# A change to a kernel

A Trainium2 kernel in raw Bass. Each change is traced through the code before it is run; then its result is given, and at the end why.

## The inputs

From the reference program:

~~~python
kernel_name = 'mk_xattn_ffn_d1_seqx_r4_c6fb13'
~~~

The reference program's inputs, by name, type and shape:

~~~text
x: float32 [4, 512, 256]
ctx_1024: float32 [4, 1024, 256]
L0_xattn_Wq: float32 [256, 256]
L0_xattn_bq: float32 [256]
L0_xattn_Wo: float32 [256, 256]
L0_xattn_bo: float32 [256]
L0_ffn_wg1: float32 [256, 64]
L0_ffn_bg1: float32 [64]
L0_ffn_wg2: float32 [64, 40]
L0_ffn_bg2: float32 [40]
L0_ffn_We: float32 [20, 256, 256]
L0_ffn_be: float32 [20, 256]
~~~

## The kernel

This version passes the check below. Parts that the changes do not touch are left out, as marked.

~~~python
from contextlib import ExitStack
import concourse.bass as bass
from concourse import mybir
ALU = mybir.AluOpType
ACT = mybir.ActivationFunctionType
AX_X = mybir.AxisListType.X
F32 = mybir.dt.float32
F32R = mybir.dt.float32r
U32 = mybir.dt.uint32
P = 128
B, L, S, D = 4, 512, 1024, 256
H = 16
E = D // H
KC = D // P
NX = 20
HID = D // 4
GH = 4
NG = H // GH
LT = L // P
ST = S // P
NT = B * LT
SCALE = float(E) ** -0.5
EPS = 1e-5
VW = E + 1
PAIRS = NX // 2
PER_GROUP = GH * S // (2 * KC * 2 * D)
LOADS = 8
RAW = 3
Q_SLABS = (0, 0, 1)
K_SLABS = (0, 1, 0)
MROW = 3 * E
HI, LO = 0, 1
TERMS = [(a, w, k) for a, w in ((HI, HI), (LO, HI), (HI, LO)) for k in range(KC)]
def wait(eng, sem, value):
    if not isinstance(value, int) or value > 0:
        eng.wait_ge(sem, value)
def mixed_kernel(nc, x, ctx_in, wq, bq, wo, bo, wg1, bg1, wg2, bg2, we, be, out):
    q_parts = nc.dram_tensor("q_parts", [B, 2, NG, GH, E, L], F32, kind="Internal").ap()
    k_parts = nc.dram_tensor("k_parts", [B, 2, NG, GH, E, S], F32, kind="Internal").ap()
    attn_rows = nc.dram_tensor("attn_rows", [B, L, D], F32, kind="Internal").ap()
    v_parts = nc.dram_tensor("v_parts", [B, NG, P, ST, GH * VW], F32, kind="Internal").ap()
    with ExitStack() as whole:
        def kept(name, shape, dt):
            return whole.enter_context(nc.sbuf_tensor(name, shape, dt))
        psum = whole.enter_context(nc.psum_tensor("psum", [P, 8, 512], F32))
        ident = kept("ident", [P, P], F32)
        wo_t = kept("wo_t", [P, 2, KC, D], F32R)
        wg1_t = kept("wg1_t", [P, 2, KC, P], F32R)
        w_t = kept("w_t", [P, PAIRS, 2, KC, 2 * D], F32R)
        k_stack = w_t[:, 0:NG * PER_GROUP].rearrange("p n a k d -> p (n a k d)").rearrange(
            "p (g j s) -> p g j s", g=NG, j=GH)
        v_stack = w_t[:, NG * PER_GROUP:PAIRS].rearrange("p n a k d -> p (n a k d)")[
            :, 0:NG * ST * GH * VW].bitcast(F32).rearrange("p (g t v) -> p g t v", g=NG, t=ST)
        q_stack = kept("q_stack", [P, NG, GH, L], F32R)
        zero_rows = kept("zero_rows", [2, L], F32)
        stack_loaded = [whole.enter_context(nc.semaphore(f"stack_loaded{g}")) for g in range(NG)]
        def load_stack(sp, b, g):
            for r, part in enumerate(Q_SLABS):
                sp.dma_start(q_stack[r * E:(r + 1) * E, g, :, :].bitcast(F32),
                             q_parts[b, part, g].rearrange("j e l -> e j l")).then_inc(stack_loaded[g], 16)
            for r, part in enumerate(K_SLABS):
                sp.dma_start(k_stack[r * E:(r + 1) * E, g, :, :].bitcast(F32),
                             k_parts[b, part, g].rearrange("j e s -> e j s")).then_inc(stack_loaded[g], 16)
            sp.dma_start(q_stack[MROW:MROW + 2, g, :, :].bitcast(F32),
                         zero_rows[:].unsqueeze(1).to_broadcast([2, GH, L])).then_inc(stack_loaded[g], 16)
            sp.dma_start(v_stack[:, g, :, :], v_parts[b, g]).then_inc(stack_loaded[g], 16)
        project(nc, psum, ident, wo_t, wg1_t, q_stack, k_stack, zero_rows, load_stack,
                x, ctx_in, wq, bq, wo, wg1, q_parts, k_parts, v_parts)
        attend_and_feed(nc, psum, ident, wo_t, wg1_t, w_t, q_stack, k_stack, v_stack, stack_loaded, load_stack,
                        attn_rows, x, bo, bg1, wg2, bg2, we, be, out)
def load_pair(sp, we, w_raw, raw_loaded, p):
    for i in range(2):
        sp.dma_start(w_raw[:, p % RAW, :, i, :], we[2 * p + i].rearrange("(k p) o -> p k o", p=P)).then_inc(
            raw_loaded[p % RAW], 16)
def project(nc, psum, ident, wo_t, wg1_t, q_stack, k_stack, zero_rows, load_stack,
            x, ctx_in, wq, bq, wo, wg1, q_parts, k_parts, v_parts):
    TILES = LT
    CH = S // L
    CHUNKS = CH + 1
    NTR = CHUNKS * KC
    TURNED = (0, 6, 0)
    PROJ, VALS = 2, (4, 6)
    with ExitStack() as ctx:
        def sb(name, shape, dt):
            return ctx.enter_context(nc.sbuf_tensor(name, shape, dt))
        def sem(name):
            return ctx.enter_context(nc.semaphore(name))
        w_nat = sb("w_nat", [P, 2, KC, D], F32)
        g_nat = sb("g_nat", [P, KC, P], F32)
        wq_t = sb("wq_t", [P, 2, KC, D], F32R)
        bq_col = sb("bq_col", [P, KC], F32)
        x_in = sb("x_in", [P, TILES, D], F32)
        c_in = [sb(f"c_in{i}", [P, TILES, D], F32) for i in range(CH)]
        stats = sb("stats", [P, TILES, 6], F32)
        mean_gap = sb("mean_gap", [P, TILES], F32)
        squares = sb("squares", [P, TILES], F32)
        gap_square = sb("gap_square", [P, TILES], F32)
        mean = sb("mean", [P, TILES], F32)
        var = sb("var", [P, TILES], F32)
        var_eps = sb("var_eps", [P, TILES], F32)
        minus_half = sb("minus_half", [P, TILES], F32)
        rstd = sb("rstd", [P, TILES], F32)
        one_row = sb("one_row", [2, P], F32)
        tok_t = [sb(f"tok_t{n}", [P, 2, KC, L], F32R) for n in range(CHUNKS)]
        k_full = [[sb(f"k_full{i}{c}", [P, L], F32) for c in range(KC)] for i in range(CH)]
        stage = [[sb(f"stage{n}{c}", [P, 2, L], F32R) for c in range(KC)] for n in range(CHUNKS)]
        v_stage = [sb(f"v_stage{i}", [P, NG, TILES, GH * VW], F32) for i in range(CH)]
        wq_loaded = sem("wq_loaded")
        consts_loaded = sem("consts_loaded")
        g_zeroed = sem("g_zeroed")
        g_loaded = sem("g_loaded")
        ident_zeroed = sem("ident_zeroed")
        ident_ready = sem("ident_ready")
        filled = sem("filled")
        cleared = sem("cleared")
        ones_set = sem("ones_set")
        wt_done = sem("wt_done")
        wt_hi = sem("wt_hi")
        wt_lo = sem("wt_lo")
        x_loaded = sem("x_loaded")
        c_loaded = [sem(f"c_loaded{i}") for i in range(CH)]
        stats_done = sem("stats_done")
        gap_done = sem("gap_done")
        squares_done = sem("squares_done")
        mean_ready = sem("mean_ready")
        square_done = sem("square_done")
        var_done = sem("var_done")
        eps_added = sem("eps_added")
        rstd_ready = sem("rstd_ready")
        norm_ready = sem("norm_ready")
        tok_done = sem("tok_done")
        tok_hi = sem("tok_hi")
        tok_lo = sem("tok_lo")
        proj_done = sem("proj_done")
        k_ready = sem("k_ready")
        proj_hi = sem("proj_hi")
        proj_lo = sem("proj_lo")
        stored = [[sem(f"stored{n}{c}") for c in range(KC)] for n in range(CHUNKS)]
        v_done = sem("v_done")
        v_ready = sem("v_ready")
        v_stored = [sem(f"v_stored{i}") for i in range(CH)]
        block = ctx.enter_context(nc.Block())
        @block.sync
        def _(sp):
            sp.dma_start(w_nat[:, 0], wq.rearrange("(c p) i -> p c i", p=P)).then_inc(wq_loaded, 16)
            sp.dma_start(bq_col[:], bq.rearrange("(c p) -> p c", p=P),
                         allow_slow_non_contiguous=True).then_inc(consts_loaded, 16)
            sp.dma_start(w_nat[:, 1], wo.rearrange("(c p) i -> p c i", p=P)).then_inc(consts_loaded, 16)
            sp.wait_ge(g_zeroed, 1)
            sp.dma_start(g_nat[:, :, 0:HID], wg1.rearrange("(k p) h -> p k h", p=P)).then_inc(g_loaded, 16)
            def store_parts(b, n):
                for c in range(KC):
                    sp.wait_ge(proj_lo, NTR * b + KC * n + c + 1)
                    for part in range(2):
                        src = stage[n][c][:, part, :].bitcast(F32)
                        rows = slice(c * P, (c + 1) * P)
                        if n == CH:
                            dst = q_parts[b, part].rearrange("g j e l -> (g j e) l")[rows, :]
                        else:
                            dst = k_parts[b, part].rearrange("g j e l -> (g j e) l")[rows, n * L:(n + 1) * L]
                        sp.dma_start(dst, src).then_inc(stored[n][c], 16)
            def store_values(b, i):
                sp.wait_ge(v_ready, 2 * TILES * b + TILES * (i + 1))
                dst = v_parts[b, :, :, i * TILES:(i + 1) * TILES, :].rearrange("g p t v -> p g t v")
                sp.dma_start(dst, v_stage[i][:]).then_inc(v_stored[i], 16)
            def batch(b):
                for i in range(CH):
                    store_parts(b, i)
                    store_values(b, i)
                store_parts(b, CH)
            def all_stored(batches):
                for n in range(CHUNKS):
                    for c in range(KC):
                        sp.wait_ge(stored[n][c], 2 * 16 * batches)
                for i in range(CH):
                    sp.wait_ge(v_stored[i], 16 * batches)
            batch(0)
            sp.wait_ge(cleared, 4)
            sp.dma_start(k_stack[MROW:MROW + 2].rearrange("p g j s -> p (g j s)").rearrange(
                "p (n l) -> p n l", l=P).bitcast(F32), one_row[:].unsqueeze(1).to_broadcast([2, NG * GH * S // P, P])
            ).then_inc(ones_set, 16)
            all_stored(1)
            load_stack(sp, 0, 0)
            with sp.Fori(1, B - 1) as b:
                batch(b)
            batch(B - 1)
            sp.wait_ge(ones_set, 16)
            all_stored(B)
        @block.gpsimd
        def _(pool):
            nc.gpsimd.memset(ident[:], 0.0).then_inc(ident_zeroed, 1)
            nc.gpsimd.memset(g_nat[:], 0.0).then_inc(g_zeroed, 1)
            pool.wait_ge(ident_zeroed, 1)
            nc.gpsimd.affine_select(out=ident[:], in_=ident[:], compare_op=ALU.not_equal, fill=1.0, base=0,
                                    pattern=[[-1, P]], channel_multiplier=1).then_inc(ident_ready, 1)
            nc.gpsimd.memset(minus_half[:], -0.5).then_inc(filled, 1)
            for i in range(CH):
                nc.gpsimd.memset(v_stage[i][:], 1.0).then_inc(filled, 1)
            pool.wait_ge(filled, 1)
            def batch(b):
                pool.wait_ge(eps_added, b + 1)
                nc.gpsimd.tensor_tensor(rstd[:], var_eps[:], minus_half[:], ALU.pow).then_inc(rstd_ready, 1)
            nc.gpsimd.memset(zero_rows[:], 0.0).then_inc(cleared, 1)
            nc.gpsimd.memset(one_row[:], 1.0).then_inc(cleared, 1)
            nc.gpsimd.memset(q_stack[:].bitcast(F32), 0.0).then_inc(cleared, 1)
            batch(0)
            nc.gpsimd.memset(k_stack[:].bitcast(F32), 0.0).then_inc(cleared, 1)
            with pool.Fori(1, B) as b:
                batch(b)
        @block.vector
        def _(dve):
            def split_weights(n, dst):
                dve.wait_ge(wt_hi, n + 1)
                src = psum[:, 2 + n, :].rearrange("p (k o) -> p k o", k=KC)
                nc.vector.tensor_tensor(dst[:, LO], src, dst[:, HI].bitcast(F32), ALU.subtract).then_inc(wt_lo, 1)
            def split_tok(b, n):
                for k in range(KC):
                    dve.wait_ge(tok_hi, NTR * b + KC * n + k + 1)
                    nc.vector.tensor_tensor(tok_t[n][:, LO, k, :], psum[:, TURNED[n] + k, :],
                                            tok_t[n][:, HI, k, :].bitcast(F32), ALU.subtract).then_inc(tok_lo, 1)
            def split_proj(b, n):
                for c in range(KC):
                    dve.wait_ge(proj_hi, NTR * b + KC * n + c + 1)
                    if n < CH:
                        nc.vector.tensor_tensor(stage[n][c][:, LO, :], k_full[n][c][:],
                                                stage[n][c][:, HI, :].bitcast(F32), ALU.subtract).then_inc(proj_lo, 1)
                    else:
                        nc.vector.scalar_tensor_tensor(
                            out=stage[n][c][:, LO, :], in0=psum[:, PROJ + c, :], scalar=bq_col[:, c:c + 1],
                            in1=stage[n][c][:, HI, :].bitcast(F32), op0=ALU.add, op1=ALU.subtract).then_inc(proj_lo, 1)
            def take_values(b, i):
                wait(dve, v_stored[i], 16 * b)
                for t in range(TILES):
                    dve.wait_ge(v_done, 2 * CH * b + 2 * i + t // 2 + 1)
                    dst = v_stage[i][:, :, t, :].rearrange("p g (j v) -> p g j v", j=GH)[:, :, :, 0:E]
                    src = psum[:, VALS[i] + t // 2, (t % 2) * D:(t % 2 + 1) * D]
                    nc.vector.tensor_copy(dst, src.rearrange("p (g j e) -> p g j e", g=NG, j=GH)).then_inc(v_ready, 1)
            def layer_norm(b):
                dve.wait_ge(x_loaded, 16 * (b + 1))
                for t in range(TILES):
                    nc.vector.bn_stats(stats[:, t, :], x_in[:, t, :]).then_inc(stats_done, 1)
                dve.wait_ge(stats_done, TILES * (b + 1))
                nc.vector.tensor_tensor(mean_gap[:], stats[:, :, 1], stats[:, :, 4], ALU.subtract).then_inc(gap_done, 1)
                nc.vector.tensor_tensor(squares[:], stats[:, :, 2], stats[:, :, 5], ALU.add).then_inc(squares_done, 1)
                dve.wait_ge(gap_done, b + 1)
                nc.vector.scalar_tensor_tensor(out=mean[:], in0=mean_gap[:], scalar=-0.5, in1=stats[:, :, 1],
                                               op0=ALU.mult, op1=ALU.add).then_inc(mean_ready, 1)
                nc.vector.scalar_tensor_tensor(out=gap_square[:], in0=mean_gap[:], scalar=0.25, in1=mean_gap[:],
                                               op0=ALU.mult, op1=ALU.mult).then_inc(square_done, 1)
                dve.wait_ge(squares_done, b + 1)
                dve.wait_ge(square_done, b + 1)
                nc.vector.scalar_tensor_tensor(out=var[:], in0=squares[:], scalar=1.0 / D, in1=gap_square[:],
                                               op0=ALU.mult, op1=ALU.add).then_inc(var_done, 1)
# ... lines 254 to 260 left out
            def batch(b, first):
                split_tok(b, 0)
                if not first:
                    split_proj(b - 1, 2)
                split_tok(b, 1)
                layer_norm(b)
                split_proj(b, 0)
                split_proj(b, 1)
                split_tok(b, 2)
                take_values(b, 0)
                take_values(b, 1)
            split_weights(0, wq_t)
            dve.wait_ge(consts_loaded, 32)
            dve.wait_ge(filled, CHUNKS)
            batch(0, True)
            with dve.Fori(1, B) as b:
                batch(b, False)
            split_proj(B - 1, 2)
            split_weights(1, wo_t)
            dve.wait_ge(wt_hi, 3)
            nc.vector.tensor_tensor(wg1_t[:, LO], g_nat[:], wg1_t[:, HI].bitcast(F32),
                                    ALU.subtract).then_inc(wt_lo, 1)
        @block.scalar
        def _(act):
            def load_tokens(b, n):
                src = x[b] if n == CH else ctx_in[b, n * L:(n + 1) * L, :]
                dst, done = (x_in, x_loaded) if n == CH else (c_in[n], c_loaded[n])
                act.dma_start(dst[:], src.rearrange("(t p) d -> p t d", p=P)).then_inc(done, 16)
            def round_weights(n, dst):
                act.wait_ge(wt_done, n + 1)
                src = psum[:, 2 + n, :].rearrange("p (k o) -> p k o", k=KC)
                nc.scalar.activation(dst[:, HI], src, ACT.Copy).then_inc(wt_hi, 1)
            def round_tok(b, n, last):
                for k in range(KC):
                    act.wait_ge(tok_done, NTR * b + KC * n + k + 1)
                    nc.scalar.activation(tok_t[n][:, HI, k, :], psum[:, TURNED[n] + k, :], ACT.Copy).then_inc(tok_hi, 1)
                if not last:
                    load_tokens(b + 1, n)
            def round_proj(b, n):
                for c in range(KC):
                    act.wait_ge(proj_done, NTR * b + KC * n + c + 1)
                    if n < CH:
                        wait(act, v_done, 2 * (CH * (b - 1) + n + 1))
                        wait(act, proj_lo, NTR * (b - 1) + KC * n + c + 1)
                        nc.scalar.activation(k_full[n][c][:], psum[:, PROJ + c, :], ACT.Identity,
                                             bias=bq_col[:, c:c + 1]).then_inc(k_ready, 1)
                for c in range(KC):
                    wait(act, stored[n][c], 2 * 16 * b)
                    if n < CH:
                        act.wait_ge(k_ready, KC * (CH * b + n) + c + 1)
                        nc.scalar.activation(stage[n][c][:, HI, :], k_full[n][c][:], ACT.Copy).then_inc(proj_hi, 1)
                    else:
                        nc.scalar.activation(stage[n][c][:, HI, :], psum[:, PROJ + c, :], ACT.Identity,
                                             bias=bq_col[:, c:c + 1]).then_inc(proj_hi, 1)
            def batch(b, first, last):
                round_tok(b, 0, last)
                if not first:
                    round_proj(b - 1, 2)
                round_tok(b, 1, last)
                round_proj(b, 0)
                round_proj(b, 1)
                round_tok(b, 2, last)
            for n in range(CHUNKS):
                load_tokens(0, n)
            round_weights(0, wq_t)
            act.wait_ge(consts_loaded, 32)
            batch(0, True, False)
            with act.Fori(1, B - 1) as b:
                batch(b, False, False)
            batch(B - 1, False, True)
            round_proj(B - 1, 2)
            round_weights(1, wo_t)
            act.wait_ge(g_loaded, 16)
            nc.scalar.activation(wg1_t[:, HI], g_nat[:], ACT.Copy).then_inc(wt_hi, 1)
        @block.tensor
        def _(pe):
            def turn_weights(n):
                for k in range(KC):
                    for c in range(KC):
                        last = nc.tensor.transpose(psum[:, 2 + n, k * D + c * P:k * D + (c + 1) * P],
                                                   w_nat[:, n, c, k * P:(k + 1) * P], ident[:])
                last.then_inc(wt_done, 1)
            def turn_tokens(b, n):
                if n == CH:
                    pe.wait_ge(norm_ready, TILES * (b + 1))
                    src = x_in
                    pe.wait_ge(tok_lo, NTR * b + KC)
                else:
                    pe.wait_ge(c_loaded[n], 16 * (b + 1))
                    src = c_in[n]
                    wait(pe, tok_lo, NTR * b)
                    if n == 1:
                        wait(pe, v_ready, TILES * CH * b)
                for k in range(KC):
                    for t in range(TILES):
                        last = nc.tensor.transpose(psum[:, TURNED[n] + k, t * P:(t + 1) * P],
                                                   src[:, t, k * P:(k + 1) * P], ident[:])
                    last.then_inc(tok_done, 1)
            def projections(b, n):
                pe.wait_ge(tok_lo, NTR * b + KC * (n + 1))
                for c in range(KC):
                    if n == 0:
                        wait(pe, proj_lo, NTR * b - KC + c + 1)
                    else:
                        pe.wait_ge(k_ready, KC * (CH * b + n - 1) + c + 1)
                    for m, (a, w, k) in enumerate(TERMS):
                        last = nc.tensor.matmul(psum[:, PROJ + c, :], wq_t[:, w, k, c * P:(c + 1) * P],
                                                tok_t[n][:, a, k, :], start=(m == 0), stop=(m == len(TERMS) - 1))
                    last.then_inc(proj_done, 1)
            def values(b, i):
                pe.wait_ge(k_ready, KC * (CH * b + i + 1))
                for pr in range(2):
                    wait(pe, v_ready, TILES * (CH * (b - 1) + i) + 2 * (pr + 1))
                    for t in (2 * pr, 2 * pr + 1):
                        for c in range(KC):
                            at = (t % 2) * D + c * P
                            last = nc.tensor.transpose(psum[:, VALS[i] + pr, at:at + P],
                                                       k_full[i][c][:, t * P:(t + 1) * P], ident[:])
                    last.then_inc(v_done, 1)
            def batch(b, first):
                turn_tokens(b, 0)
                if not first:
                    projections(b - 1, 2)
                turn_tokens(b, 1)
                projections(b, 0)
                projections(b, 1)
                turn_tokens(b, 2)
                values(b, 0)
                values(b, 1)
            pe.wait_ge(ident_ready, 1)
            pe.wait_ge(wq_loaded, 16)
            turn_weights(0)
            pe.wait_ge(wt_lo, 1)
            batch(0, True)
            with pe.Fori(1, B) as b:
                batch(b, False)
            projections(B - 1, 2)
            pe.wait_ge(consts_loaded, 32)
            pe.wait_ge(proj_lo, NTR * B)
            turn_weights(1)
def attend_and_feed(nc, psum, ident, wo_t, wg1_t, w_t, q_stack, k_stack, v_stack, stack_loaded, load_stack,
                    attn_rows, x, bo, bg1, wg2, bg2, we, be, out):
    ITEMS = LT * GH * 2
    PB = 2
    LAG = 1
    TOP = 8
    EXPERT, TURNED, LOGITS = 0, 4, 5
    SUMS, FIRST_SUMS = (6, 7), (6, 5)
    PER = 2 * LT
    with ExitStack() as ctx:
        def sb(name, shape, dt):
            return ctx.enter_context(nc.sbuf_tensor(name, shape, dt))
        def sem(name):
            return ctx.enter_context(nc.semaphore(name))
        probs = sb("probs", [P, PB, GH, L], F32)
        max_part = sb("max_part", [P, 2, GH, LT, 2], F32)
        neg_max = sb("neg_max", [P, GH, LT], F32)
        max_split = sb("max_split", [P, 2, GH, LT], F32R)
        max_rows = sb("max_rows", [2 * GH * LT, P], F32)
        o_raw = sb("o_raw", [P, L], F32)
        recip = sb("recip", [P, LT, GH], F32)
        attn_out = sb("attn_out", [P, 2, GH, LT, E], F32)
        w_raw = sb("w_raw", [P, RAW, KC, 2, D], F32)
        total = sb("total", [P, NT, D], F32)
        attn = [q_stack[:, 1, 2 * i:2 * i + 2].rearrange("p j l -> p (j l)").bitcast(F32).rearrange(
            "p (t d) -> p t d", t=LT) for i in range(2)]
        x_again = sb("x_again", [P, LT, D], F32)
        x_bias = sb("x_bias", [P, LT, D], F32)
        attn_t = sb("attn_t", [P, 2, KC, L], F32R)
        x2_norm = sb("x2_norm", [P, LT, D], F32)
        x2_t = [sb("x2_t", [P, 2, KC, L], F32R), q_stack[:, 0].rearrange("p (a k) l -> p a k l", a=2)]
        hidden = sb("hidden", [HID, L], F32)
        bo_row = sb("bo_row", [P, D], F32)
        bg1_col = sb("bg1_col", [HID, 1], F32)
        wg2_sb = sb("wg2_sb", [HID, NX], F32)
        bg2_row = sb("bg2_row", [P, NX], F32)
        be_sb = sb("be_sb", [NX, D], F32)
        stats2 = sb("stats2", [P, LT, 6], F32)
        moments2 = sb("moments2", [P, LT, 2], F32)
        var2 = sb("var2", [P, LT], F32)
        minus_half2 = sb("minus_half2", [P, LT], F32)
        rstd2 = sb("rstd2", [P, LT], F32)
        iota_x = sb("iota_x", [P, NX], F32)
        logits = sb("logits", [P, LT, NX], F32)
        shifted = sb("shifted", [P, LT, NX], F32)
        neg_top = sb("neg_top", [P, LT], F32)
        exps = sb("exps", [P, LT, NX], F32)
        exp_sum = sb("exp_sum", [P, LT], F32)
        sum_inv = sb("sum_inv", [P, LT], F32)
        route_probs = sb("route_probs", [P, LT, NX], F32)
        top = sb("top", [P, LT, TOP], F32)
        top_at = sb("top_at", [P, LT, TOP], U32)
        top_at_f = sb("top_at_f", [P, LT, 2], F32)
        picked = sb("picked", [P, 2, LT, NX], F32)
        gates = sb("gates", [P, 2, LT, NX], F32)
        gates_t = o_raw[0:NX]
        scores_done = sem("scores_done")
        scores_read = sem("scores_read")
        max_ready = sem("max_ready")
        hi_ready = sem("hi_ready")
        split_ready = sem("split_ready")
        max_turned = sem("max_turned")
        max_copied = sem("max_copied")
        max_placed = sem("max_placed")
        keyed_done = sem("keyed_done")
        exp_done = sem("exp_done")
        out_done = sem("out_done")
        out_copied = sem("out_copied")
        out_turned = sem("out_turned")
        recip_ready = sem("recip_ready")
        out_ready = sem("out_ready")
        attn_stored = [sem(f"attn_stored{i}") for i in range(2)]
        raw_loaded = [sem(f"raw_loaded{i}") for i in range(RAW)]
        small_loaded = sem("small_loaded")
        bo_loaded = sem("bo_loaded")
        consts_ready = sem("consts_ready")
        x_loaded = sem("x2_loaded")
        attn_loaded = [sem(f"attn_loaded{i}") for i in range(2)]
        bias_added = sem("bias_added")
        w_hi = sem("w_hi")
        w_lo = sem("w_lo")
        at_done = sem("at_done")
        at_hi = sem("at_hi")
        at_lo = sem("at_lo")
        proj_done = sem("oproj_done")
        total_ready = sem("total_ready")
        stats_done = sem("stats2_done")
        moments_done = sem("moments2_done")
        eps_added = sem("eps2_added")
        rstd_ready = sem("rstd2_ready")
        norm_ready = sem("norm2_ready")
        x2_done = sem("x2_done")
        x2_hi = sem("x2_hi")
        x2_lo = sem("x2_lo")
        hidden_done = sem("hidden_done")
        hidden_ready = sem("hidden_ready")
        logits_done = sem("logits_done")
        logits_ready = sem("logits_ready")
        neg_top_ready = sem("neg_top_ready")
        shifted_ready = sem("shifted_ready")
        exps_ready = sem("exps_ready")
        sum_ready = sem("sum_ready")
        inv_ready = sem("inv_ready")
        probs_ready = sem("probs_ready")
        top_ready = sem("top_ready")
        at_ready = sem("at_ready")
        at_f_ready = sem("at_f_ready")
        picked_ready = sem("picked_ready")
        gates_ready = sem("gates_ready")
        gates_turned = sem("gates_turned")
        gates_copied = sem("gates_copied")
        bias_done = sem("bias_done")
        bias_in = sem("bias_in")
        expert_done = sem("expert_done")
        expert_in = sem("expert_in")
        out_stored = sem("out_stored")
        KEYED, MAXB, OUTB = 0, 4, 7
        TURN_OUT, TURN_MAX = LAG, 5
        EXTRAS = (0, TURN_OUT, TURN_MAX, ST - 1)
        FIRST = ITEMS * 3 // 2
        def slot(st, i):
            return MAXB + (4 * st + i + sum(e < st for e in EXTRAS)) % 3
        TURN_ATTENTION, PROJECT_OUT, TURN_NORM, HIDE = (2, 5), (2, 7), (3, 4), (3, 6)
        ROUNDED = ((1, 3), (1, 4), (2, 3))
        SMALL = 4
        def pairs(eng, one, first, last):
            if last - first == 1:
                one(first)
            else:
                with eng.Fori(first, last) as p:
                    one(p)
        block = ctx.enter_context(nc.Block())
        @block.gpsimd
        def _(pool):
            pool.dma_start(bo_row[:], bo.partition_broadcast(P)).then_inc(bo_loaded, 16)
            nc.gpsimd.memset(minus_half2[:], -0.5).then_inc(consts_ready, 1)
            nc.gpsimd.iota(iota_x[:], pattern=[[1, NX]], base=0, channel_multiplier=0,
                           allow_small_or_imprecise_dtypes=True).then_inc(consts_ready, 1)
            pool.wait_ge(consts_ready, 1)
            pool.wait_ge(bo_loaded, 16)
            def add_bias(c):
                pool.wait_ge(x_loaded, 16 * (c + 1))
                wait(pool, total_ready, 2 * c)
                nc.gpsimd.tensor_tensor(x_bias[:], x_again[:],
                                        bo_row[:].unsqueeze(1).to_broadcast([P, LT, D]), ALU.add).then_inc(bias_added, 1)
            def split_weights(p):
                pool.wait_ge(w_hi, p + 1)
                nc.gpsimd.tensor_tensor(w_t[:, p, LO], w_raw[:, p % RAW].rearrange("p k i o -> p k (i o)"),
                                        w_t[:, p, HI].bitcast(F32), ALU.subtract).then_inc(w_lo, 1)
            def invert(c):
                pool.wait_ge(eps_added, c + 1)
                nc.gpsimd.tensor_tensor(rstd2[:], var2[:], minus_half2[:], ALU.pow).then_inc(rstd_ready, 1)
            split_weights(0)
            split_weights(1)
            add_bias(0)
            split_weights(2)
            invert(0)
            add_bias(1)
            for p in range(RAW, PAIRS // 2):
                split_weights(p)
            invert(1)
            for p in range(PAIRS // 2, PAIRS):
                split_weights(p)
                if p == PAIRS // 2:
                    add_bias(2)
            for c in range(2, B):
                invert(c)
                if c + 1 < B:
                    add_bias(c + 1)
        @block.sync
        def _(sp):
            def place_max(count, g):
                sp.wait_ge(max_copied, count)
                for part in range(2):
                    sp.dma_start(q_stack[MROW + part:MROW + part + 1, g, :, :].bitcast(F32),
                                 max_rows[part * GH * LT:(part + 1) * GH * LT, :]).then_inc(max_placed, 16)
            def load_attn(c):
                for i in range(2):
                    sp.wait_ge(attn_stored[i], 16 * NG // 2 * (c + 1))
                wait(sp, at_done, KC * (c - 1))
                sp.dma_start(attn[c % 2][:], attn_rows[c].rearrange("(t p) d -> p t d", p=P)).then_inc(
                    attn_loaded[c % 2], 16)
            def load_x(c):
                wait(sp, bias_added, c)
                sp.dma_start(x_again[:], x[c].rearrange("(t p) d -> p t d", p=P)).then_inc(x_loaded, 16)
            def load_weights(p):
                sp.wait_ge(w_lo, p - RAW + 1)
                load_pair(sp, we, w_raw, raw_loaded, p)
            for g in range(1, NG):
                load_stack(sp, 0, g)
            place_max(1, 0)
            for p in range(RAW):
                load_pair(sp, we, w_raw, raw_loaded, p)
            load_x(0)
            sp.dma_start(bg1_col[:], bg1.rearrange("(h o) -> h o", o=1), allow_slow_non_contiguous=True).then_inc(small_loaded, 16)
            sp.dma_start(wg2_sb[:], wg2[:, 0:NX]).then_inc(small_loaded, 16)
            sp.dma_start(bg2_row[:], bg2[0:NX].partition_broadcast(P)).then_inc(small_loaded, 16)
            sp.dma_start(be_sb[:], be).then_inc(small_loaded, 16)
            def batch(b, last):
                for g in range(NG):
                    if last and g == 2:
                        sp.wait_ge(out_done, ST * (NG * b + 2))
                        load_attn(0)
                        load_weights(RAW)
                        load_weights(RAW + 1)
                    if not (last and g == NG - 1):
                        place_max(NG * b + g + 2, (g + 1) % NG)
                    if not last:
                        sp.wait_ge(out_done, ST * (NG * b + g + 1))
                        load_stack(sp, b + 1, g)
                    sp.wait_ge(out_ready, NG * b + g + 1)
                    rows = attn_rows[b].rearrange("l d -> (l d)").rearrange(
                        "(h p x) -> p h x", h=H, p=P)[:, g * GH:(g + 1) * GH, :]
                    sp.dma_start(rows, attn_out[:, g % 2].rearrange("p j t e -> p j (t e)")).then_inc(attn_stored[g % 2], 16)
            batch(0, False)
            with sp.Fori(1, B - 1) as b:
                batch(b, False)
            batch(B - 1, True)
            load_attn(1)
            load_x(1)
            load_attn(2)
            load_weights(RAW + 2)
            load_x(2)
            load_weights(RAW + 3)
            load_attn(3)
            for p in range(RAW + 4, PAIRS):
                load_weights(p)
            load_x(3)
            for c in range(B):
                sp.wait_ge(expert_in, PER * PAIRS * (c + 1))
                sp.dma_start(out[c].rearrange("(t p) d -> p t d", p=P),
                             total[:, LT * c:LT * (c + 1), :]).then_inc(out_stored, 16)
            sp.wait_ge(out_stored, 16 * B)
        @block.scalar
        def _(act):
            def copy_max(count, bank):
                act.wait_ge(max_turned, count)
                wait(act, max_placed, 32 * (count - 1))
                nc.scalar.activation(max_rows[:], psum[0:2 * GH * LT, bank, 0:P], ACT.Copy).then_inc(max_copied, 1)
            def copy_out(count):
                act.wait_ge(out_done, ST * count)
                wait(act, out_turned, count - 1)
                nc.scalar.activation(o_raw[:], psum[:, OUTB, :], ACT.Copy).then_inc(out_copied, 1)
            def batch(b, first, last):
                for g in range(NG):
                    for st in range(ST):
                        step = ST * (NG * b + g) + st
                        for i in range(2):
                            act.wait_ge(keyed_done, 2 * step + i + 1)
                            if i == 0:
                                wait(act, out_done, step - PB + 1)
                            nc.scalar.activation(
                                probs[:, st % PB, 2 * i:2 * i + 2, :], psum[:, KEYED + 2 * i:KEYED + 2 * i + 2, :],
                                ACT.Exp, scale=SCALE).then_inc(exp_done, 1)
                        if st == LAG - 1 and not (first and g == 0):
                            copy_out(NG * b + g)
                        if st == TURN_MAX and not (last and g == NG - 1):
                            copy_max(NG * b + g + 2, slot(TURN_MAX, 4))
                        if last and (g, st) in ROUNDED:
                            round_weights(ROUNDED.index((g, st)))
            def round_weights(p):
                act.wait_ge(raw_loaded[p % RAW], 32 * (p // RAW + 1))
                act.wait_ge(out_done, ST * (NG * (B - 1) + min(p // PER_GROUP + 1, NG)))
                nc.scalar.activation(w_t[:, p, HI], w_raw[:, p % RAW].rearrange("p k i o -> p k (i o)"),
                                     ACT.Copy).then_inc(w_hi, 1)
            def round_attention(c):
                wait(act, proj_done, 2 * c)
                for k in range(KC):
                    act.wait_ge(at_done, KC * c + k + 1)
                    nc.scalar.activation(attn_t[:, HI, k, :], psum[:, TURNED + k, :], ACT.Copy).then_inc(at_hi, 1)
            def round_norm(c):
                wait(act, expert_done, LT * PAIRS * (c - 1))
                wait(act, hidden_done, c - 1)
                for k in range(KC):
                    act.wait_ge(x2_done, KC * c + k + 1)
                    nc.scalar.activation(x2_t[c % 2][:, HI, k, :], psum[:, TURNED + k, :], ACT.Copy).then_inc(x2_hi, 1)
            def gelu(c):
                act.wait_ge(hidden_done, c + 1)
                wait(act, logits_done, c)
                nc.scalar.activation(hidden[:], psum[0:HID, SUMS[0], :], ACT.Gelu, bias=bg1_col[:]).then_inc(hidden_ready, 1)
            def exp(c):
                act.wait_ge(shifted_ready, c + 1)
                nc.scalar.activation(exps[:], shifted[:], ACT.Exp).then_inc(exps_ready, 1)
            def copy_gates(c):
                act.wait_ge(gates_turned, c + 1)
                wait(act, bias_done, 2 * c)
                nc.scalar.activation(gates_t, psum[0:NX, TURNED, :], ACT.Copy).then_inc(gates_copied, 1)
# ... lines 688 to 714 left out
        def _(dve):
            def reduce(n, group, i, bank):
                dve.wait_ge(scores_done, n + 1)
                nc.vector.tensor_reduce(max_part[:, group % 2, i // 2 % GH, i // 8, i % 2:i % 2 + 1],
                                        psum[:, bank, :], AX_X, ALU.max).then_inc(scores_read, 1)
# ... lines 720 to 729 left out
            def normalise(count, b, g, bank):
                dve.wait_ge(out_turned, count)
                turned = psum[:, bank, :].rearrange("p (t j e) -> p t j e", t=LT, j=GH)
                nc.vector.reciprocal(recip[:], turned[:, :, :, E]).then_inc(recip_ready, 1)
                dve.wait_ge(recip_ready, count)
                wait(dve, attn_stored[g % 2], 16 * (NG // 2 * b + g // 2))
                dst = attn_out[:, g % 2].rearrange("p j t e -> p t j e")
                nc.vector.tensor_tensor(dst, turned[:, :, :, 0:E],
                                        recip[:].unsqueeze(3).to_broadcast([P, LT, GH, E]), ALU.mult).then_inc(out_ready, 1)
            def round_here(done, c, dst, hi_made):
                for k in range(KC):
                    dve.wait_ge(done, KC * c + k + 1)
                    nc.vector.tensor_copy(dst[:, HI, k, :], psum[:, TURNED + k, :]).then_inc(hi_made, 1)
            def split_attention(c):
                for k in range(KC):
                    dve.wait_ge(at_hi, KC * c + k + 1)
                    nc.vector.tensor_tensor(attn_t[:, LO, k, :], psum[:, TURNED + k, :],
                                            attn_t[:, HI, k, :].bitcast(F32), ALU.subtract).then_inc(at_lo, 1)
# ... lines 748 to 763 left out
            def norm(c):
                dve.wait_ge(rstd_ready, c + 1)
                wait(dve, x2_done, KC * c)
                for t in range(LT):
                    nc.vector.tensor_scalar(x2_norm[:, t, :], total[:, LT * c + t, :], moments2[:, t, 0:1],
                                            rstd2[:, t:t + 1], ALU.subtract, ALU.mult).then_inc(norm_ready, 1)
            def split_norm(c):
                for k in range(KC):
                    dve.wait_ge(x2_hi, KC * c + k + 1)
                    nc.vector.tensor_tensor(x2_t[c % 2][:, LO, k, :], psum[:, TURNED + k, :],
                                            x2_t[c % 2][:, HI, k, :].bitcast(F32), ALU.subtract).then_inc(x2_lo, 1)
# ... lines 775 to 836 left out
            def batch(b, first, last):
                for g in range(NG):
                    for st in range(ST):
                        step, step_in = ST * (NG * b + g) + st, ST * g + st
                        ahead = 1 if st < ST // 2 else 2
                        if not (last and g + ahead >= NG):
                            for i in range(4):
                                reduce(FIRST + 4 * step + i, g + ahead, (FIRST + 4 * step_in + i) % ITEMS, slot(st, i))
                        if st == TURN_OUT and not (first and g == 0):
                            normalise(NG * b + g, b, g - 1, slot(TURN_OUT, 4))
                        if st == 3 and not (last and g == NG - 1):
                            split_max(NG * b + g + 2, g + 1)
                        if last and (g, st) == TURN_ATTENTION:
                            round_here(at_done, 0, attn_t, at_hi)
                            split_attention(0)
                        if last and (g, st) == PROJECT_OUT:
                            residual(0)
                            norm(0)
                        if last and (g, st) == TURN_NORM:
                            round_here(x2_done, 0, x2_t[0], x2_hi)
                            split_norm(0)
# ... lines 858 to 868 left out
                def run(first, last):
                    pairs(dve, lambda p: experts(c, p), first, last)
# ... lines 871 to 900 left out
        def _(pe):
            def scores(g, i, bank):
                t, j, half = i // 8, i // 2 % GH, i % 2
                nc.tensor.matmul(psum[:, bank, :], q_stack[:, g, j, t * P:(t + 1) * P],
                                 k_stack[:, g, j, half * 512:(half + 1) * 512], start=True,
                                 stop=True).then_inc(scores_done, 1)
            def turn_max(count, bank):
                pe.wait_ge(split_ready, count)
                nc.tensor.transpose(psum[0:2 * GH * LT, bank, 0:P], max_split[:].rearrange(
                    "p a j t -> p (a j t)").bitcast(F32), ident[:]).then_inc(max_turned, 1)
            def turn_out(count, bank):
                pe.wait_ge(out_copied, count)
                queries = o_raw[:].rearrange("c (p t) -> c p t", t=LT)
                for t in range(LT):
                    last = nc.tensor.transpose(psum[:, bank, t * P:(t + 1) * P], queries[:, :, t], ident[:])
                last.then_inc(out_turned, 1)
            def keyed(step, g, st, i):
                if not (isinstance(step, int) and step == 0):
                    pe.wait_ge(exp_done, 2 * step + i - 1)
                for j in (2 * i, 2 * i + 1):
                    last = nc.tensor.matmul(psum[:, KEYED + j, :], k_stack[:, g, j, st * P:(st + 1) * P],
                                            q_stack[:, g, j, :], start=True, stop=True)
                last.then_inc(keyed_done, 1)
            def weigh(step, g, st):
                pe.wait_ge(exp_done, 2 * (step + 1))
                for j in range(GH):
                    last = nc.tensor.matmul(psum[32 * j:32 * j + VW, OUTB, :], v_stack[:, g, st, j * VW:(j + 1) * VW],
                                            probs[:, st % PB, j, :], start=(st == 0), stop=(st == ST - 1),
                                            skip_group_check=True)
                last.then_inc(out_done, 1)
            def turn_attention(c):
# ... lines 932 to 937 left out
                for k in range(KC):
                    for t in range(LT):
                        last = nc.tensor.transpose(psum[:, TURNED + k, t * P:(t + 1) * P],
                                                   attn[c % 2][:, t, k * P:(k + 1) * P], ident[:])
                    last.then_inc(at_done, 1)
            def project_out(c):
                pe.wait_ge(at_lo, KC * (c + 1))
                for h in range(2):
# ... lines 946 to 948 left out
                    for u in range(2):
                        t = 2 * h + u
                        for m, (a, w, k) in enumerate(TERMS):
                            last = nc.tensor.matmul(psum[:, (SUMS if c else FIRST_SUMS)[h], u * D:(u + 1) * D],
                                                    attn_t[:, a, k, t * P:(t + 1) * P], wo_t[:, w, k, :],
                                                    start=(m == 0), stop=(m == len(TERMS) - 1))
                    last.then_inc(proj_done, 1)
            def turn_norm(c):
# ... lines 957 to 959 left out
                for k in range(KC):
                    for t in range(LT):
                        last = nc.tensor.transpose(psum[:, TURNED + k, t * P:(t + 1) * P],
                                                   x2_norm[:, t, k * P:(k + 1) * P], ident[:])
                    last.then_inc(x2_done, 1)
            def hide(c):
                pe.wait_ge(x2_lo, KC * (c + 1))
                for m, (a, w, k) in enumerate(TERMS):
                    last = nc.tensor.matmul(psum[:, SUMS[0], :], wg1_t[:, w, k, :], x2_t[c % 2][:, a, k, :],
                                            start=(m == 0), stop=(m == len(TERMS) - 1))
                last.then_inc(hidden_done, 1)
            def score(c):
                pe.wait_ge(hidden_ready, c + 1)
                for t in range(LT):
                    last = nc.tensor.matmul(psum[:, LOGITS, t * NX:(t + 1) * NX], hidden[:, t * P:(t + 1) * P],
                                            wg2_sb[:], start=True, stop=True)
                last.then_inc(logits_done, 1)
            def turn_gates(c):
                pe.wait_ge(gates_ready, c + 1)
                for t in range(LT):
                    last = nc.tensor.transpose(psum[0:NX, TURNED, t * P:(t + 1) * P], gates[:, c % 2, t, :], ident[:])
                last.then_inc(gates_turned, 1)
            def bias(c):
# ... lines 983 to 1001 left out
            pe.wait_ge(stack_loaded[0], 16 * LOADS)
            nc.tensor.matmul(psum[:, OUTB, :], q_stack[:, 0, 0, 0:P], q_stack[:, 0, 0, :], start=True, stop=True)
            for i in range(ITEMS):
                wait(pe, scores_read, i - 2)
# ... lines 1006 to 1011 left out
            def batch(b, first, last):
                for g in range(NG):
                    for st in range(ST):
                        step = ST * (NG * b + g) + st
                        if st == 0:
                            pe.wait_ge(max_placed, 32 * (NG * b + g + 1))
                        ahead = 1 if st < ST // 2 else 2
                        maxima = not (last and g + ahead >= NG)
                        if maxima and st == ST // 2:
                            pe.wait_ge(stack_loaded[(g + 2) % NG], 16 * LOADS * (b + 1 + (g + 2) // NG))
                        def item(i):
                            if not maxima:
                                return
                            n = FIRST + 4 * step + i
                            if (st - 1) % ST in EXTRAS and i < 2:
                                pe.wait_ge(scores_read, n - 1)
                            elif (st - 1) % ST in EXTRAS and i == 2:
                                if st == TURN_OUT + 1:
                                    wait(pe, out_ready, NG * b + g)
                                if st == TURN_MAX + 1:
                                    pe.wait_ge(max_copied, NG * b + g + 2)
                            else:
                                pe.wait_ge(scores_read, n - 2)
                            scores((g + ahead) % NG, (FIRST + 4 * (ST * g + st) + i) % ITEMS, slot(st, i))
                        keyed(step, g, st, 0)
                        item(0)
                        keyed(step, g, st, 1)
                        item(1)
                        item(2)
                        if not (first and g == 0 and st < LAG):
                            if st == LAG:
                                wait(pe, out_copied, NG * b + g)
                            weigh(step - LAG, (g if st >= LAG else g - 1) % NG, (st - LAG) % ST)
                        item(3)
                        if st == TURN_OUT and not (first and g == 0):
                            if maxima:
                                pe.wait_ge(scores_read, FIRST + 4 * step + 2)
                            else:
                                pe.wait_ge(out_ready, NG * b + g - 1)
                            turn_out(NG * b + g, slot(TURN_OUT, 4))
                        if st == TURN_MAX and not (last and g == NG - 1):
                            if maxima:
                                pe.wait_ge(scores_read, FIRST + 4 * step + 2)
                            turn_max(NG * b + g + 2, slot(TURN_MAX, 4))
                        if last and (g, st) == TURN_ATTENTION:
                            turn_attention(0)
                        if last and (g, st) == PROJECT_OUT:
                            project_out(0)
                        if last and (g, st) == TURN_NORM:
                            turn_norm(0)
                        if last and (g, st) == HIDE:
                            hide(0)
# ... lines 1064 to 1072 left out
                def run(first, last):
                    pairs(pe, lambda p: experts(c, p), first, last)
# ... lines 1075 to 1099 left out
_INS = ['x', 'ctx_1024', 'L0_xattn_Wq', 'L0_xattn_bq', 'L0_xattn_Wo', 'L0_xattn_bo', 'L0_ffn_wg1', 'L0_ffn_bg1',
        'L0_ffn_wg2', 'L0_ffn_bg2', 'L0_ffn_We', 'L0_ffn_be']
_OUT = ((B, L, D), 'float32')
def kernel(**inputs):
# ... lines 1104 to 1109 left out
    for name in _INS:
        a = _np.ascontiguousarray(inputs[name])
        arrays[f"in_{name}_dram"] = a
        args.append(nc.dram_tensor(f"in_{name}_dram", a.shape, _mybir.dt.from_np(a.dtype), kind="ExternalInput").ap())
    args.append(nc.dram_tensor("out_dram", _OUT[0], _mybir.dt.from_np(_np.dtype(_OUT[1])), kind="ExternalOutput").ap())
# ... lines 1115 to 1118 left out
~~~

## The check

Each version is built for the chip and then run in the instruction-level simulator with its race detector on. The run must end, and the outputs must be finite and agree with the reference within bounds. A version can fail by a data race, a semaphore race, a deadlock, NaN or inf, wrong values, a read of memory that it has not written, or a refusal by the build. The simulator fills memory that was never written with NaN and refuses most reads of bytes that still belong to an earlier tile.

## Change 1, to the kernel above

~~~diff
--- before.py
+++ after.py
@@ -64,15 +64,23 @@
             sp.dma_start(q_stack[MROW:MROW + 2, g, :, :].bitcast(F32),
                          zero_rows[:].unsqueeze(1).to_broadcast([2, GH, L])).then_inc(stack_loaded[g], 16)
             sp.dma_start(v_stack[:, g, :, :], v_parts[b, g]).then_inc(stack_loaded[g], 16)
-        project(nc, psum, ident, wo_t, wg1_t, q_stack, k_stack, zero_rows, load_stack,
+        stored = [[whole.enter_context(nc.semaphore(f"stored{n}{c}")) for c in range(KC)] for n in range(S // L + 1)]
+        v_stored = [whole.enter_context(nc.semaphore(f"v_stored{i}")) for i in range(S // L)]
+        def wait_stored(sp, batches):
+            for by_chunk in stored:
+                for done in by_chunk:
+                    sp.wait_ge(done, 2 * 16 * batches)
+            for done in v_stored:
+                sp.wait_ge(done, 16 * batches)
+        project(nc, psum, ident, wo_t, wg1_t, q_stack, k_stack, zero_rows, load_stack, stored, v_stored, wait_stored,
                 x, ctx_in, wq, bq, wo, wg1, q_parts, k_parts, v_parts)
         attend_and_feed(nc, psum, ident, wo_t, wg1_t, w_t, q_stack, k_stack, v_stack, stack_loaded, load_stack,
-                        attn_rows, x, bo, bg1, wg2, bg2, we, be, out)
+                        wait_stored, attn_rows, x, bo, bg1, wg2, bg2, we, be, out)
 def load_pair(sp, we, w_raw, raw_loaded, p):
     for i in range(2):
         sp.dma_start(w_raw[:, p % RAW, :, i, :], we[2 * p + i].rearrange("(k p) o -> p k o", p=P)).then_inc(
             raw_loaded[p % RAW], 16)
-def project(nc, psum, ident, wo_t, wg1_t, q_stack, k_stack, zero_rows, load_stack,
+def project(nc, psum, ident, wo_t, wg1_t, q_stack, k_stack, zero_rows, load_stack, stored, v_stored, wait_stored,
             x, ctx_in, wq, bq, wo, wg1, q_parts, k_parts, v_parts):
     TILES = LT
     CH = S // L
@@ -135,10 +143,8 @@
         k_ready = sem("k_ready")
         proj_hi = sem("proj_hi")
         proj_lo = sem("proj_lo")
-        stored = [[sem(f"stored{n}{c}") for c in range(KC)] for n in range(CHUNKS)]
         v_done = sem("v_done")
         v_ready = sem("v_ready")
-        v_stored = [sem(f"v_stored{i}") for i in range(CH)]
         block = ctx.enter_context(nc.Block())
         @block.sync
         def _(sp):
@@ -168,24 +174,17 @@
                     store_parts(b, i)
                     store_values(b, i)
                 store_parts(b, CH)
-            def all_stored(batches):
-                for n in range(CHUNKS):
-                    for c in range(KC):
-                        sp.wait_ge(stored[n][c], 2 * 16 * batches)
-                for i in range(CH):
-                    sp.wait_ge(v_stored[i], 16 * batches)
             batch(0)
             sp.wait_ge(cleared, 4)
             sp.dma_start(k_stack[MROW:MROW + 2].rearrange("p g j s -> p (g j s)").rearrange(
                 "p (n l) -> p n l", l=P).bitcast(F32), one_row[:].unsqueeze(1).to_broadcast([2, NG * GH * S // P, P])
             ).then_inc(ones_set, 16)
-            all_stored(1)
+            wait_stored(sp, 1)
             load_stack(sp, 0, 0)
             with sp.Fori(1, B - 1) as b:
                 batch(b)
             batch(B - 1)
             sp.wait_ge(ones_set, 16)
-            all_stored(B)
         @block.gpsimd
         def _(pool):
             nc.gpsimd.memset(ident[:], 0.0).then_inc(ident_zeroed, 1)
@@ -399,7 +398,7 @@
             pe.wait_ge(proj_lo, NTR * B)
             turn_weights(1)
 def attend_and_feed(nc, psum, ident, wo_t, wg1_t, w_t, q_stack, k_stack, v_stack, stack_loaded, load_stack,
-                    attn_rows, x, bo, bg1, wg2, bg2, we, be, out):
+                    wait_stored, attn_rows, x, bo, bg1, wg2, bg2, we, be, out):
     ITEMS = LT * GH * 2
     PB = 2
     LAG = 1
@@ -532,12 +531,11 @@
         block = ctx.enter_context(nc.Block())
         @block.gpsimd
         def _(pool):
-            pool.dma_start(bo_row[:], bo.partition_broadcast(P)).then_inc(bo_loaded, 16)
+            pool.wait_ge(bo_loaded, 16)
             nc.gpsimd.memset(minus_half2[:], -0.5).then_inc(consts_ready, 1)
             nc.gpsimd.iota(iota_x[:], pattern=[[1, NX]], base=0, channel_multiplier=0,
                            allow_small_or_imprecise_dtypes=True).then_inc(consts_ready, 1)
             pool.wait_ge(consts_ready, 1)
-            pool.wait_ge(bo_loaded, 16)
             def add_bias(c):
                 pool.wait_ge(x_loaded, 16 * (c + 1))
                 wait(pool, total_ready, 2 * c)
@@ -588,6 +586,8 @@
                 load_pair(sp, we, w_raw, raw_loaded, p)
             for g in range(1, NG):
                 load_stack(sp, 0, g)
+            wait_stored(sp, B)
+            sp.dma_start(bo_row[:], bo.partition_broadcast(P)).then_inc(bo_loaded, 16)
             place_max(1, 0)
             for p in range(RAW):
                 load_pair(sp, we, w_raw, raw_loaded, p)
~~~

### Trace

1. The diff, hunk by hunk.
 - `mixed_kernel`: the semaphores `stored` (3 x 2) and `v_stored` (2) move to the outer stack, a helper `wait_stored(sp, batches)` appears, and both callees get new arguments.
 - `project` signature: takes `stored, v_stored, wait_stored`.
 - `project` body: the local `stored` and `v_stored` go.
 - `project` sync: `all_stored` goes, `all_stored(1)` becomes `wait_stored(sp, 1)`, and the last `all_stored(B)` is removed.
 - `attend_and_feed` signature: takes `wait_stored`.
 - `attend_and_feed` gpsimd: the `bo_row` DMA leaves this queue, and `pool.wait_ge(bo_loaded, 16)` moves in front of `memset(minus_half2)` and `iota`.
 - `attend_and_feed` sync: after the `load_stack(sp, 0, g)` loop come `wait_stored(sp, B)` and the `bo_row` DMA, before `place_max(1, 0)`.

2. Names and counts. `S // L + 1` is 1024 // 512 + 1 = 3, equal to `CHUNKS`, and `S // L` is 2, equal to `CH`. Indices `stored[n][c]` and `v_stored[i]` stay in range. Both calls pass the new arguments in the signature's position. The outer scope now holds 4 + 8 semaphores beside roughly 65 in the second phase, under the 256 on the core that the Trainium skill gives, of which some are reserved.

3. Values of `wait_stored`. Each batch gives `stored[n][c]` two DMAs of 16, so 32 per batch, and `v_stored[i]` 16. `wait_stored(sp, 1)` waits for 32 and 16, when only batch 0 has been issued by this same sync program; all issued increments are needed, so no later DMA can fill the count. `wait_stored(sp, 4)` waits for 128 and 64, again everything issued. The ACT wait `32 * b` and the DVE wait `16 * b` come when exactly b batches are issued, because `store_parts(b, n)` needs `proj_lo` produced after them. Keeping these semaphores alive also means that no in-flight increment lands on a number reused by the second phase.

4. DRAM reads before the new wait. `load_stack(sp, 0, 1..3)` runs before `wait_stored(sp, B)`. It reads `q_parts[0]`, `k_parts[0]` and `v_parts[0]`, whose stores `wait_stored(sp, 1)` covered in the first block. The stores possibly in flight write index b up to 3, other bytes. The next loads, `load_stack(sp, b + 1, g)`, follow the full wait on the same sync program. Its SBUF targets in `q_stack` and `k_stack` belong to the outer scope; `cleared` at 4 and `ones_set` at 16 are still waited for in the first block.

5. The lost wait: can a store of batch 3 still read `stage` or `v_stage` while the second phase writes the same SBUF bytes? Both phases allocate on the same freed space, so offsets per partition matter, counted from the end of the outer tensors.
 First phase: `w_nat` 4096, `g_nat` 1024, `wq_t` 4096, `bq_col` 8, `x_in` 4096, `c_in` 8192, reaching 21512; `stats` 96, eight small tensors 128, `one_row` 512, reaching 22248; `tok_t` 24576, reaching 46824; `k_full` 8192, reaching 55016; `stage` 6 x 4096, so 55016 to 79592; `v_stage` 2 x 4352, so to 88296.
 Second phase: `probs` 16384, `max_part` 256, `neg_max` 64, `max_split` 128, `max_rows` 512, `o_raw` 2048, `recip` 64, `attn_out` 2048, reaching 21504; `w_raw` 12288 to 33792; `total` 16384 to 50176; `x_again` to 54272; `x_bias` to 58368; `attn_t` to 66560; `x2_norm` to 70656; `x2_t` to 78848; `hidden` to 80896; `bo_row` to 81920; then the small constants, `minus_half2`, `iota_x`, logits and gates, to about 86 KiB decimal.
 So the dangerous names are `x_bias` and everything after it. A few bytes of alignment padding do not change that list.

6. Who writes the dangerous names early?
 - Pool: `minus_half2` and `iota_x` overlap `v_stage`. Both now follow `pool.wait_ge(bo_loaded, 16)`, and `bo_loaded` is raised only by a DMA that sync issues after `wait_stored(sp, B)`. That orders them. `add_bias(0)` follows on the same program.
 - Sync: `bo_row`, `bg1_col`, `wg2_sb`, `bg2_row` and `be_sb` are all issued after the wait, as are `w_raw` and `x_again`.
 - DVE, ACT and PE: before the first `place_max`, only the opening scores run. `reduce` writes `max_part` at 16384, the first maxima go to `max_split`, and `copy_max` writes `max_rows`. All lie under 21504, away from 55016.
 - From the first step, `keyed` sits behind `pe.wait_ge(max_placed, 32)`, and `place_max(1, 0)` is issued after `wait_stored(sp, B)`. `probs`, `o_raw` and the last batch's `attn_t`, `x2_norm`, `x2_t` writes therefore inherit the order.
 The openings of ACT and DVE in the second block are left out, as are `split_max` and `residual`; nothing printed suggests an early write there beyond the maxima.

7. Data that the second phase's writes could still meet: `w_nat`, `c_in`, `x_in` lie under `probs`, `max_part` and the rest. Their loads were waited for by PE through `c_loaded`, or by DVE through `x_loaded`, and their readers ended with engine work in the first block. No outstanding store reads them, so only `stage` and `v_stage` stay in question, which step 6 settles.

8. The moved `bo_row` DMA. `bo.partition_broadcast(P)` to an F32 tile has no cast or accumulate, so the hardware queue may take it; `bg2_row` uses the same form from sync. `bo_loaded` keeps one producer. The reader `add_bias` on Pool is behind the wait at 16.

9. Could the moved Pool wait close a cycle? Pool now stops until sync has issued the `bo_row` DMA. Before that, sync runs three `load_stack` calls without waits and `wait_stored`, whose increments come only from stores already issued. None depends on Pool. `place_max(1, 0)` follows and needs `max_copied`, produced by PE, DVE and ACT from `stack_loaded[0]`, which was issued in the first block, and `stack_loaded[1]`, whose loads sync has issued by then. The consumers of `consts_ready` see it later, but it arrives.

10. Forecast. The riskiest new access is the Pool `memset` of `minus_half2` over bytes that `v_stage` stores may still read; `pool.wait_ge(bo_loaded, 16)` behind `wait_stored(sp, B)` closes it. The remaining doubt is an early write in the unprinted lines. The version is expected to pass.

Verdict before the run: it passes the check (chance of passing: 88 in 100).

### Result

The version passed the check.

## Why change 1 passed

A near version failed with a data race:

~~~text
RaceCondition: Single-core race (core 0)
WRITE(bo_row) without proper synchronization with prior op READ(v_stage0) that updates v_stored0 to 64, but this WRITE only waited on v_stored0 >= 48. Both are SDMA packets (numbered per (queue, engine) ring, over the whole run, in the order their producers registered them): prior is packets on HWDGE queue of SP (qSPDynamicHW) engines 0,1,2,3,4,5,6,7,8,9,10,11,12,13,14,15 (#59 on engine 0); current is packets on SWDGE queue 0 (qPoolDynamic) engines 0,1,2,3,4,5,6,7,8,9,10,11,12,13,14,15 (#0 on engine 0): different DMA queues, and nothing but a waited semaphore orders packets across queues. Reme [cut]
[cut]
~~~

From that version to this one:

~~~diff
--- before.py
+++ after.py
@@ -532,10 +532,9 @@
         @block.gpsimd
         def _(pool):
-            pool.dma_start(bo_row[:], bo.partition_broadcast(P)).then_inc(bo_loaded, 16)
+            pool.wait_ge(bo_loaded, 16)
             nc.gpsimd.memset(minus_half2[:], -0.5).then_inc(consts_ready, 1)
             nc.gpsimd.iota(iota_x[:], pattern=[[1, NX]], base=0, channel_multiplier=0,
                            allow_small_or_imprecise_dtypes=True).then_inc(consts_ready, 1)
             pool.wait_ge(consts_ready, 1)
-            pool.wait_ge(bo_loaded, 16)
             def add_bias(c):
                 pool.wait_ge(x_loaded, 16 * (c + 1))
@@ -589,4 +588,5 @@
                 load_stack(sp, 0, g)
             wait_stored(sp, B)
+            sp.dma_start(bo_row[:], bo.partition_broadcast(P)).then_inc(bo_loaded, 16)
             place_max(1, 0)
             for p in range(RAW):
~~~

Dropping `all_stored(B)` from the first block lets the last stores still read `stage` and `v_stage` when the second block begins on the same SBUF bytes. The riskiest place is Pool's opening. By the allocation order, and with alignment padding left out, `bo_row` lies at 80896 to 81920, `minus_half2` at 83252 and `iota_x` at 83284, counted from the end of the outer tensors. All three fall inside `v_stage0`, 79592 to 83944.

Now `pool.wait_ge(bo_loaded, 16)` comes before both Pool writes. The only producer of `bo_loaded` is the sync DMA issued after `wait_stored(sp, B)`, which needs 128 on each `stored` semaphore and 64 on each `v_stored`, that is, every store.

In the near version `pool.dma_start(bo_row[:], ...)` opened the Pool queue with no such wait. The message names the pair: WRITE(bo_row) against READ(v_stage0), which takes `v_stored0` to 64 while only 48 had been waited for. The 48 is likely DVE's `wait(dve, v_stored[i], 16 * b)` at b = 3. In that version `minus_half2` and `iota_x` were likely exposed too; the message does not name them.

The deciding rule comes from the message: across DMA queues, only a waited semaphore orders packets. The Trainium skill's DMA page agrees that the completion semaphore is the ordering an author has.

On a chip. No chip run of this version is shown, and a pass in the simulator leaves that open.

The trace in hindsight. The forecast was right. Step 6 decided it, on the byte offsets of step 5, which recount correctly, alignment padding left out. Step 7 is false in one detail: it lists `w_nat` and says "Their loads were waited for by PE through `c_loaded`, or by DVE through `x_loaded`". The loads of `w_nat` are waited for through `wq_loaded` (16) and `consts_loaded` (32); the conclusion stands. Step 3 gives a reason that holds only for ACT's wait: `v_stored` is raised by `store_values(b, i)`, which needs `v_ready`, not by `store_parts(b, n)` with `proj_lo`; its count of b batches stands. Step 6 rested partly on unprinted lines: the openings of ACT and DVE, part of PE's opening, `split_max` and `residual`. The pass settles for the simulator the doubt about an early write there, and shows that the moved wait closes no cycle.

To carry over. When a wait for outstanding stores moves past a block boundary, lay out the SBUF offsets of both blocks and check that every engine's first write over the stores' source bytes follows the moved wait, directly or through a semaphore raised after it.
